# Routed-output hand-off before the gathers: per-ring store counts computed on the device, and the order in which the pool queue gathers the groups

A Trainium2 kernel in raw Bass, reviewed for correctness before it was run.

## The reference

~~~python
import numpy as np
import jax
import jax.numpy as jnp
def _softmax(x, axis=-1):
    return jax.nn.softmax(x, axis=axis)
def _gelu(x):
    return jax.nn.gelu(x, approximate=True)
def _silu(x):
    return jax.nn.silu(x)
def _sigmoid(x):
    return jax.nn.sigmoid(x)
def _layernorm(x, axis=-1, eps=1e-05):
    m = jnp.mean(x, axis=axis, keepdims=True)
    v = jnp.var(x, axis=axis, keepdims=True)
    return (x - m) / jnp.sqrt(v + eps)
def _scatter_add(tgt, idx, src, axis=0):
    return tgt.at[idx].add(src)
def _segment_sum(src, seg, n):
    return jax.ops.segment_sum(src, seg, n)
kernel_name = 'mk_macaron_d1_jaxref_r4_055775'
def setup_inputs(seed: int=0):
    np.random.seed(seed)
    _w = jnp.asarray
    def _L0_attn_setup():
        import jax, jax.numpy as jnp
        import numpy as np
        D_MODEL = 256
        D_STATE = 16
        D_CONV = 4
        EXPAND = 2
        D_INNER = D_MODEL * EXPAND
        B_SZ = 2
        SEQ = 1024
        key = jax.random.key(seed)
        ks = jax.random.split(key, 11)
        rn = lambda i, shape, scale=1.0: jax.random.normal(ks[i], shape, jnp.float32) * scale
        return {'x': rn(0, (B_SZ, SEQ, D_MODEL)), 'W_in': rn(1, (D_MODEL, D_INNER), D_MODEL ** (-0.5)), 'b_in': rn(2, (D_INNER,), 0.01), 'conv_w': rn(3, (D_INNER, 1, D_CONV), 0.1), 'conv_b': rn(4, (D_INNER,), 0.01), 'A': rn(5, (D_STATE, D_STATE), 0.1), 'Bp': rn(6, (D_STATE,)), 'Cp': rn(7, (D_STATE,)), 'Dp': rn(8, (1,)), 'W_out': rn(9, (D_INNER, D_MODEL), D_INNER ** (-0.5)), 'b_out': rn(10, (D_MODEL,), 0.01)}
    _L0_attn_in = _L0_attn_setup()
    def _L0_ffn_setup():
        import jax, jax.numpy as jnp
        import numpy as np
        B, S, H, F, E = (1, 512, 256, 512, 8)
        def _swiglu(x, wg, wu, wd):
            return jax.nn.silu(x @ wg.T) * (x @ wu.T) @ wd.T
        key = jax.random.key(seed)
        ks = jax.random.split(key, 8)
        sc = 1.0 / np.sqrt(H)
        scf = 1.0 / np.sqrt(F)
        return {'hidden_states': jax.random.normal(ks[0], (B, S, H), jnp.float32), 'gate_w': jax.random.normal(ks[1], (E, H), jnp.float32) * sc, 'shared_gate': jax.random.normal(ks[2], (F, H), jnp.float32) * sc, 'shared_up': jax.random.normal(ks[3], (F, H), jnp.float32) * sc, 'shared_down': jax.random.normal(ks[4], (H, F), jnp.float32) * scf, 'r_gate': jax.random.normal(ks[5], (E, F, H), jnp.float32) * sc, 'r_up': jax.random.normal(ks[6], (E, F, H), jnp.float32) * sc, 'r_down': jax.random.normal(ks[7], (E, H, F), jnp.float32) * scf}
    _L0_ffn_in = _L0_ffn_setup()
    _d = {'L0_attn_x': _L0_attn_in['x'], 'L0_attn_W_in': _L0_attn_in['W_in'], 'L0_attn_b_in': _L0_attn_in['b_in'], 'L0_attn_conv_w': _L0_attn_in['conv_w'], 'L0_attn_conv_b': _L0_attn_in['conv_b'], 'L0_attn_A': _L0_attn_in['A'], 'L0_attn_Bp': _L0_attn_in['Bp'], 'L0_attn_Cp': _L0_attn_in['Cp'], 'L0_attn_Dp': _L0_attn_in['Dp'], 'L0_attn_W_out': _L0_attn_in['W_out'], 'L0_attn_b_out': _L0_attn_in['b_out'], 'L0_ffn_gate_w': _L0_ffn_in['gate_w'], 'L0_ffn_shared_gate': _L0_ffn_in['shared_gate'], 'L0_ffn_shared_up': _L0_ffn_in['shared_up'], 'L0_ffn_shared_down': _L0_ffn_in['shared_down'], 'L0_ffn_r_gate': _L0_ffn_in['r_gate'], 'L0_ffn_r_up': _L0_ffn_in['r_up'], 'L0_ffn_r_down': _L0_ffn_in['r_down']}
    _x0 = _d['L0_attn_x']
    _d['L0_attn_x'] = jax.random.normal(jax.random.fold_in(jax.random.key(seed), 1), (2, 2048, 256), dtype=_x0.dtype)
    del _x0
    return _d
def reference(L0_attn_x, L0_attn_W_in, L0_attn_b_in, L0_attn_conv_w, L0_attn_conv_b, L0_attn_A, L0_attn_Bp, L0_attn_Cp, L0_attn_Dp, L0_attn_W_out, L0_attn_b_out, L0_ffn_gate_w, L0_ffn_shared_gate, L0_ffn_shared_up, L0_ffn_shared_down, L0_ffn_r_gate, L0_ffn_r_up, L0_ffn_r_down):
    def _L0_attn_ref(x, W_in, b_in, conv_w, conv_b, A, Bp, Cp, Dp, W_out, b_out):
        import jax, jax.numpy as jnp
        import numpy as np
        D_MODEL = 256
        D_STATE = 16
        D_CONV = 4
        EXPAND = 2
        D_INNER = D_MODEL * EXPAND
        B_SZ = 2
        SEQ = 1024
        Bsz, S, _ = x.shape
        d_inner = W_in.shape[1]
        u = x @ W_in + b_in
        u = u.transpose(0, 2, 1)
        u = jax.lax.conv_general_dilated(u, conv_w, window_strides=(1,), padding=[(D_CONV - 1, 0)], dimension_numbers=('NCH', 'OIH', 'NCH'), feature_group_count=d_inner) + conv_b[None, :, None]
        u = u.transpose(0, 2, 1)
        At = jnp.tanh(A)
        def step(h, u_t):
            h = jnp.einsum('ij,bdj->bdi', At, h) + u_t[..., None] * Bp
            y = jnp.einsum('j,bdj->bd', Cp, h) + Dp[0] * u_t
            return (h, y)
        h0 = jnp.zeros((Bsz, d_inner, Bp.shape[0]), x.dtype)
        _, ys = jax.lax.scan(step, h0, u.transpose(1, 0, 2))
        y = jax.nn.silu(ys.transpose(1, 0, 2))
        return y @ W_out + b_out
    def _L0_ffn_ref(hidden_states, gate_w, shared_gate, shared_up, shared_down, r_gate, r_up, r_down):
        import jax, jax.numpy as jnp
        import numpy as np
        B, S, H, F, E = (1, 512, 256, 512, 8)
        def _swiglu(x, wg, wu, wd):
            return jax.nn.silu(x @ wg.T) * (x @ wu.T) @ wd.T
        b, s, h = hidden_states.shape
        x = hidden_states.reshape(-1, h)
        shared_out = _swiglu(x, shared_gate, shared_up, shared_down)
        logits = x @ gate_w.T
        top_id = jnp.argmax(logits, axis=-1)
        score = jax.nn.sigmoid(jnp.max(logits, axis=-1))
        xs = x * score[:, None]
        def body(acc, ws):
            wg, wu, wd, e = ws
            xe = jnp.where((top_id == e)[:, None], xs, 0.0)
            return (acc + _swiglu(xe, wg, wu, wd), None)
        acc0 = jnp.zeros_like(x)
        routed_out, _ = jax.lax.scan(body, acc0, (r_gate, r_up, r_down, jnp.arange(E)))
        return (shared_out + routed_out).reshape(b, s, h)
    x = L0_attn_x
    x = x + 0.5 * _L0_ffn_ref(_layernorm(x, axis=-1), L0_ffn_gate_w, L0_ffn_shared_gate, L0_ffn_shared_up, L0_ffn_shared_down, L0_ffn_r_gate, L0_ffn_r_up, L0_ffn_r_down)
    x = x + _L0_attn_ref(_layernorm(x, axis=-1), L0_attn_W_in, L0_attn_b_in, L0_attn_conv_w, L0_attn_conv_b, L0_attn_A, L0_attn_Bp, L0_attn_Cp, L0_attn_Dp, L0_attn_W_out, L0_attn_b_out)
    x = x + 0.5 * _L0_ffn_ref(_layernorm(x, axis=-1), L0_ffn_gate_w, L0_ffn_shared_gate, L0_ffn_shared_up, L0_ffn_shared_down, L0_ffn_r_gate, L0_ffn_r_up, L0_ffn_r_down)
    return x
_drawn_inputs = setup_inputs
def setup_inputs(seed=0):
    import zlib
    import numpy as np
    out = dict(_drawn_inputs(seed))
    spreads = {}
    factors = {'L0_attn_b_in': 5.005, 'L0_attn_b_out': 4.562}
    for name, (base, spread) in spreads.items():
        noise = np.random.default_rng([zlib.crc32(name.encode()), seed]).standard_normal(out[name].shape)
        drawn = base * np.exp(spread * noise) if base else spread * noise
        out[name] = jnp.asarray(drawn.astype(out[name].dtype))
    for name, factor in factors.items():
        out[name] = (out[name] * factor).astype(out[name].dtype)
    return out
~~~

## The kernel before

This version passed the check below.

Parts that the change does not touch are left out, as marked.

~~~python
from contextlib import ExitStack
import concourse.bass as bass
from concourse import mybir
F32 = mybir.dt.float32
F32R = mybir.dt.float32r
BF16 = mybir.dt.bfloat16
I32 = mybir.dt.int32
ALU = mybir.AluOpType
ACT = mybir.ActivationFunctionType
AX = mybir.AxisListType
P = 128
LN_EPS = 1e-5
def build(nc, x, w_routed, w_shared, gate_w, w_in, w_out, vecs, b_in, b_out, ssm_a, ssm_bc, ssm_d, out):
    T, H = x.shape
    E, _, W = w_routed.shape
    C = w_in.shape[2]
    N = ssm_a.shape[0]
    KB = H // P
    FB = W // (2 * KB * P + H)
    F = FB * P
    CB = C // P
    GT = 4
    GN = GT * P
    NT = T // P
    NG = NT // GT
    NB = 2
    GB = NG // NB
    NH = NG // 2
    NS = NT + E - 1
    RING = 3
    ROW_RING = 5
    assert NS % RING == 0 and W == 2 * KB * F + FB * H and GT == CB == FB
    UP0, DN0 = KB * F, 2 * KB * F
    ZERO_STORES = -(-NS // (2 * GT))
    CH = 2 * P
    NC = GB * GN // CH
    FH = KB * P
    RG = 32
    xt = x.rearrange("(t p) h -> p t h", p=P)
    ot = out.rearrange("(t p) h -> p t h", p=P)
    xs_dram = nc.dram_tensor("xs_sorted", (NS * P, H), F32, kind="Internal").ap()
    ys_dram = nc.dram_tensor("ys_sorted", (NS * P, H), F32, kind="Internal").ap()
    xt_dram = nc.dram_tensor("xT_kept", (NG * P, KB * GN), F32, kind="Internal").ap()
# ... lines 44 to 46 left out
    k_dram = nc.dram_tensor("k_padded", (1, P + CH), F32, kind="Internal")
    s_dram = nc.dram_tensor("step_response", (NC, CH), F32, kind="Internal")
    with ExitStack() as ctx:
        def sb(name, shape, dt, stack=ctx):
            return stack.enter_context(nc.sbuf_tensor(name, shape, dt))
        def sem(name):
            return ctx.enter_context(nc.semaphore(name))
# ... lines 54 to 65 left out
        ident = sb("ident", [P, P], F32)
        anti = sb("anti", [P, P], F32)
        upper = sb("upper", [P, P], BF16)
        ones = sb("ones", [P, P], BF16)
        ones_r = sb("ones_r", [P, P], F32R)
        gw_f = sb("gw_f", [P, KB, RG], F32)
        tt_hi = sb("tt_hi", [P, CH], F32R)
        tt_lo = sb("tt_lo", [P, CH], F32R)
        va = sb("va", [P, 2, P], F32R)
        vb = sb("vb", [P, 2, P], F32R)
        qq = sb("qq", [P, P], F32R)
        oo = sb("oo", [P, CH], F32R)
        neg1 = sb("neg1", [1, P], F32)
        bo_hl = sb("bo_hl", [P, H], F32R)
        HH = sb("HH", [P, NB, FH], F32R)
        vec = sb("vec", [P, CB, 5], F32)
        stats = sb("stats", [P, 4, GT, 6], F32)
        mv = sb("mv", [P, NG + 2, GT, 2], F32)
        ve = sb("ve", [P, 4, GT], F32)
        rstd = sb("rstd", [P, NG + 2, GT], F32)
        shift = sb("shift", [P, NG + 2, GT], F32)
        rscale = sb("rscale", [P, NG, GT], F32)
        halo = sb("halo", [P, 4, CB, 3], F32)
        edge = sb("edge", [P, 4, CB, 3], F32)
        mhalf = sb("mhalf", [P, GT], F32)
        lg = sb("lg", [P, NT, RG], F32)
        mx = sb("mx", [P, NT], F32)
        score = sb("score", [P, NT], F32)
        pos = sb("pos", [P, NT], I32)
        slot_e = sb("slot_e", [1, NS], I32)
        after_e = sb("after_e", [1, E], I32)
        shp = [P, NT, E]
        eq = sb("eq", shp, F32)
        oh = sb("oh", shp, BF16)
        pfx = sb("pfx", [P, 2, NT, E], F32)
        cum = sb("cum", [P, E, NT], F32)
        within = sb("within", [P, E, NT], F32)
        pref = sb("pref", [P, 1, E], F32)
        thr = sb("thr", [P, 1, NT], F32)
        sidx = sb("sidx", [1, NS, 1], F32)
        cmp_t = sb("cmp_t", [P, E, NT], F32)
        m2 = sb("m2", [P, NT], F32)
        ne = sb("ne", [P, 4, E], F32)
        se = sb("se", [1, NS, E - 1], F32)
        sef = sb("sef", [1, NS], F32)
        A2 = sb("A2", [N, 2 * N], F32)
        bc = sb("bc", [N, 2], F32)
        dd = sb("dd", [NC, 1], F32)
        PQ = sb("PQ", [N, 2, 2, N], F32)
        At = sb("At", [N, N], F32)
        VO = sb("VO", [N, 2, CH], F32)
        SS = sb("SS", [N, CH], F32)
        GS = sb("GS", [N, 1 + NC], F32)
        CP = sb("CP", [N, NC], F32)
        RS = sb("RS", [N, P], F32)
        QR = sb("QR", [N, P], F32)
        OQ = sb("OQ", [N, CH], F32)
        VR = sb("VR", [P, 2, P], F32)
        QF = sb("QF", [P, P], F32)
        ST = sb("ST", [NC, CH], F32)
        kpad = sb("kpad", [1, P + CH], F32)
        HV = sb("HV", [P, CH], F32)
# ... lines 128 to 135 left out
        final = ExitStack()
        yr = sb("yr", [P, (NT // GT - NH - 1) * GT, H], F32, final)
        final.close()
        spare = ExitStack()
# ... lines 140 to 163 left out
        def bank(name):
            return ctx.enter_context(nc.psum_tensor(name, [P, 512], F32))
        B = [bank(f"bank{i}") for i in range(8)]
        XT = B[0:2]
        LG = B[0]
        G2, U2, D2 = B[2:4], B[4:6], B[6:8]
        UB, ZB, OB, SB_ = B[2:4], B[4:6], B[6:8], B[1]
        PF = (B[0], G2[0])
        R1_LG = (D2[0],) * (FB + 1) + (G2[1], U2[1], G2[1])
        LAST_LG = D2[0]
# ... lines 174 to 246 left out
        s_d = sem("down_done")
        s_add = sem("shared_added")
        s_wraw = sem("wr_raw_loaded")
        s_wh = sem("wr_hi_done")
# ... lines 251 to 263 left out
        s_ye = sem("m_y_copied")
        s_yst = [sem(f"y_stored{j}") for j in range(RING)]
        s_ga = [sem(f"gathered{g}") for g in range(NG)]
        s_fad = sem("gathered_rows_added")
# ... lines 268 to 314 left out
        ORDER = ((0, 7, 1, 2, 4, 5, 6, 3), (6, 7, 0, 1, 2, 3, 4, 5))
        def group_of(n): return n % NB * GB + n // NB
        def n_of(g): return g % GB * NB + g // GB
        def half_groups(L, half): return ORDER[L][1:NH + 1] if half == 0 else ORDER[L][NH + 1:]
        def c_s(L, g): return L * NG + ORDER[L].index(g)
        def load_of(L, g): return ORDER[L].index(g) - 2
# ... lines 321 to 327 left out
        KEPT = (ORDER[0][2:], tuple(n_of(g) for g in ORDER[1][2:]))
# ... lines 329 to 335 left out
        ON_ACT = (1, 3, 4, 5)
        ON_DVE = (0, 2, 6, 7)
# ... lines 338 to 342 left out
        LATE = half_groups(1, 1)
        ADDED = [{}, {3: (LATE[0],)}, {2: (LATE[1],), FB: (LATE[2],)}]
        GATHERED = (6, 7, LATE[0], 0, LATE[1], 1, LATE[2], 2)
# ... lines 346 to 352 left out
        def _(pe):
# ... lines 354 to 416 left out
            def prefix(L, o):
# ... lines 418 to 420 left out
                pe.matmul(o[:, NT * E:2 * NT * E], ones[:, :], oh[:, :, :].rearrange("p t e -> p e t"),
                          start=False, stop=True, skip_group_check=True).then_inc(s_pf, 1)
            def shared_gu(L, g, fb, between=None):
                n = c_s(L, g)
                if fb == 0:
# ... lines 426 to 495 left out
            MXT, MG, MU, MHT, MY = B[0], B[2], B[3], B[4], B[6]
# ... lines 497 to 546 left out
            def routed_slots(L):
# ... lines 548 to 556 left out
                done = each * loops
                pe.wait_ge(s_add, 2 * (L * NG + NH + 1))
                with pe.Fori(0, loops) as h:
                    routed_steps(L, each * h + 1, RING * h, each)
# ... lines 561 to 615 left out
            def b_out_part(n):
                if n == 0:
                    pe.wait_ge(s_add, 2 * NG)
                else:
                    pe.wait_ge(s_x2, 2 * n)
# ... lines 621 to 752 left out
        def _(act):
# ... lines 754 to 815 left out
            MXT, MG, MHT, MY = B[0], B[2], B[4], B[6]
# ... lines 817 to 819 left out
            def m_y(L, s, j, use, fresh):
                act.wait_ge(s_slot, L * NS + s + 2)
                if not fresh:
                    act.wait_ge(s_yst[j], 16 * (L * (NS // RING) + use))
                act.activation(rows[:, GT + j, :], MY[:, 0:H], ACT.Copy, scale=0.5).then_inc(s_ye, 1)
            def routed_body(L, i, first=False, last=False):
# ... lines 826 to 1013 left out
            s_hi(0, 0, 0)
            ws_high(1, None)
            r1_copy(4)
            s_hi(0, 0, 1)
# ... lines 1018 to 1034 left out
        def _(dve):
# ... lines 1036 to 1053 left out
            def norm_apply(g):
# ... lines 1055 to 1057 left out
                for t in range(GT):
                    ins = dve.tensor_scalar(xg[:, g % 2, t, :], acc[:, g * GT + t, :],
                                            mv[:, g, t, 0:1], rstd[:, g, t:t + 1],
                                            ALU.subtract, ALU.mult)
                ins.then_inc(s_xn, 1)
            def ln2_stats(n):
                wait_apart(dve, s_ga[group_of(n)], 64)
                if n >= 2:
                    dve.wait_ge(s_xa, n - 1)
# ... lines 1067 to 1073 left out
            steps = [0]
            def chained(ins):
                steps[0] += 1
                ins.then_inc(s_rt, 1)
                dve.wait_ge(s_rt, steps[0])
            def choose(L):
                def b3(ap):
                    return ap.unsqueeze(2).to_broadcast([P, NT, E])
                dve.wait_ge(s_lgc, (L + 1) * NG)
                dve.wait_ge(s_const, 11)
                dve.tensor_reduce(mx[:, :], lg[:, :, 0:E], AX.X, ALU.max).then_inc(s_mx, 1)
                dve.wait_ge(s_mx, L + 1)
                chained(dve.tensor_tensor(eq[:, :, :], lg[:, :, 0:E], b3(mx[:, :]), ALU.is_equal))
                chained(dve.tensor_tensor(eq[:, :, :], eq[:, :, :], pref[:, :, :].to_broadcast([P, NT, E]), ALU.mult))
                chained(dve.tensor_reduce(m2[:, :], eq[:, :, :], AX.X, ALU.max))
                dve.tensor_tensor(oh[:, :, :], eq[:, :, :], b3(m2[:, :]), ALU.is_equal).then_inc(s_oh, 1)
            def slot_tables(L):
                dve.wait_ge(s_pfc, L + 1)
                def flat(ap):
                    return ap.rearrange("p e t -> p (e t)")
                chained(dve.tensor_tensor_scan(flat(cum[:, :, :]), flat(within[:, :, :]),
                                               pfx[:, 1, :, :].rearrange("p t e -> p (t e)"), 0.0, ALU.mult, ALU.add))
                chained(dve.tensor_tensor(cmp_t[:, :, :], cum[:, :, NT - 1:NT].to_broadcast([P, E, NT]),
                                       thr[:, :, :].to_broadcast([P, E, NT]), ALU.is_gt))
                chained(dve.tensor_reduce(ne[:, 3, :], cmp_t[:, :, :], AX.X, ALU.add))
                chained(dve.tensor_tensor_scan(ne[:, 0, :], within[:, 0, 1:E + 1], ne[:, 3, :], 0.0, ALU.mult, ALU.add))
                chained(dve.tensor_tensor(ne[:, 1, :], ne[:, 0, :], ne[:, 3, :], ALU.subtract))
                dve.tensor_scalar(ne[:, 2, :], ne[:, 1, :], float(P), None, ALU.mult).then_inc(s_cum, 1)
                dve.tensor_copy(after_e[:, :], ne[0:1, 0, :])
                return ne[:, 0, :]
            def slot_experts(src):
                chained(dve.tensor_tensor(se[:, :, :], sidx[:, :, :].to_broadcast([1, NS, E - 1]),
                                       src[0:1, 0:E - 1].unsqueeze(1).to_broadcast([1, NS, E - 1]), ALU.is_ge))
                chained(dve.tensor_reduce(sef[:, :], se[:, :, :], AX.X, ALU.add))
                dve.tensor_copy(slot_e[:, :], sef[:, :]).then_inc(s_tab, 1)
            def s_mult(L, g, fb):
                q = 4 * c_s(L, g) + fb
                dve.wait_ge(s_sg, q + 1)
                dve.wait_ge(s_u, q + 1)
                dve.tensor_tensor(hf[:, fb % 2, :], sg[:, fb % 2, :], U2[fb % 2][:, :],
                                  ALU.mult).then_inc(s_h, 1)
            def s_lo(L, g, fb):
                dve.wait_ge(s_hh, 4 * c_s(L, g) + fb + 1)
                lo(hT_lo[:, fb, :], hf[:, fb % 2, :], hT_hi[:, fb, :]).then_inc(s_hl, 1)
            def setup_response():
                dve.wait_ge(s_rsp, 1)
                dve.tensor_copy(kpad[:, P - 1:P - 1 + CH], B[0][0:1, 0:CH]).then_inc(s_rsv, 1)
                dve.tensor_copy(OQ[:, :], B[0][0:N, CH:2 * CH])
                dve.tensor_copy(QF[:, :], B[1][:, CH:CH + P])
                dve.tensor_copy(VR[:, :, :], B[1][:, 0:CH].rearrange("p (s m) -> p s m", s=2)).then_inc(s_rsv, 1)
                dve.wait_ge(s_rsv, 2)
                dve.tensor_tensor(kpad[:, P - 1:P], kpad[:, P - 1:P], dd[0:1, :], ALU.add).then_inc(s_rsv, 1)
            def setup_rows_lo():
                dve.wait_ge(s_flp, 2)
                dve.tensor_scalar(ST[:, :], B[1][0:NC, 0:CH], dd[:, :], None, ALU.add).then_inc(s_flv, 1)
                dve.wait_ge(s_fla, 1)
                ls = slice(3 * RG, 4 * RG)
                for s in range(2):
                    lo(va[:, s, RG:RG + N], B[0][:, s * P + RG:s * P + RG + N], va[:, s, RG:RG + N])
                    dve.memset(f32(vb[:, s, RG:2 * RG]), 0.0)
                lo(oo[ls, :], B[0][ls, CH:2 * CH], oo[ls, :]).then_inc(s_flv, 1)
            def setup_toeplitz_lo():
# ... lines 1136 to 1145 left out
            def add_shared(L, g, halves=(0, 1)):
                n = c_s(L, g)
                dve.wait_ge(s_scl, n + 1)
                for a in halves:
                    dve.wait_ge(s_d, 2 * n + a + 1)
                    half = acc[:, bass.ds(g * GT + 2 * a, 2), :]
                    dve.scalar_tensor_tensor(half, D2[a][:, :].rearrange("p (t h) -> p t h", t=2), 0.5, half,
                                             ALU.mult, ALU.add).then_inc(s_add, 1)
            def shared_group(L, half, i):
                groups = half_groups(L, half)
                g = groups[i]
                n = c_s(L, g)
                for fb in range(FB):
                    if half == 0:
                        for k in SCALED[i].get(fb, ()):
                            scale_rows(L, k)
                    if L == 1 and half == 1:
                        for row_group in ADDED[i].get(fb, ()):
                            add_rows(row_group)
                    if fb >= 2:
# ... lines 1166 to 1185 left out
                if half == 0:
                    for k in SCALED[i].get(FB, ()):
                        scale_rows(L, k)
                if L == 1 and half == 1:
                    for row_group in ADDED[i].get(FB, ()):
                        add_rows(row_group)
                    if g == LATE[-1]:
# ... lines 1193 to 1232 left out
            def add_rows(g):
                dve.wait_ge(s_ga[g], 2 * 16 * GT)
                if g != LATE[-1]:
                    dve.wait_ge(s_add, 2 * (c_s(1, g) + 1))
                dve.tensor_tensor(tiles(acc, g), tiles(acc, g), yr[:, bass.ds(LATE.index(g) * GT, GT), :],
                                  ALU.add).then_inc(s_fad, 1)
            def row_scales(L):
                dve.wait_ge(s_sc, L + 1)
                dve.tensor_tensor(rscale[:, :, :], rstd[:, 0:NG, :], score[:, :].rearrange("p (g t) -> p g t", t=GT),
                                  ALU.mult).then_inc(s_rsc, 1)
                dve.wait_ge(s_rsc, L + 1)
            def scale_rows(L, k):
# ... lines 1245 to 1249 left out
                for t in range(GT):
                    ins = dve.tensor_scalar(row_buffer(k)[:, t, :], acc[:, g * GT + t, :], mv[:, g, t, 0:1],
                                            rscale[:, g, t:t + 1], ALU.subtract, ALU.mult)
                ins.then_inc(s_scl, 1)
            def shared(L, half):
# ... lines 1255 to 1267 left out
            SCALED = ({}, {2: (5,), FB: (6,)}, {1: (7,)}, {})
            MXT, MU, MHT = B[0], B[3], B[4]
# ... lines 1270 to 1273 left out
            def routed_body(L, i, last=False):
                for j in range(RING):
                    s = i * RING + j
                    dve.wait_ge(s_msg, L * NS + s + 1)
                    dve.wait_ge(s_mu, L * NS + s + 1)
                    dve.tensor_tensor(hf[:, 0, :], sg[:, 0, :], MU[:, :], ALU.mult).then_inc(s_mh, 1)
                    if not (last and j == RING - 1):
                        m_x_lo(L, s + 1)
# ... lines 1282 to 1288 left out
            def w_in_bias():
                dve.wait_ge(s_csum, 1)
                for kb in range(KB):
                    ws = wio_raw[:, 0, kb * C:(kb + 1) * C]
                    dve.scalar_tensor_tensor(ws, B[7][:, :], -1.0 / H, ws, ALU.mult, ALU.add).then_inc(s_wfix, 1)
            def ln2_lo(n):
                dve.wait_ge(s_xnh, n + 1)
# ... lines 1296 to 1304 left out
            def taps(n, cb):
# ... lines 1306 to 1308 left out
                for k in (2, 1, 0):
# ... lines 1310 to 1312 left out
                    dve.scalar_tensor_tensor(vb_[:, d:GN], UB[cb % 2][:, 0:GN - d], vec[:, cb, k:k + 1], vb_[:, d:GN],
                                             ALU.mult, ALU.add).then_inc(s_tap if k else s_v, 1)
            def add_out(n, a):
                dve.wait_ge(s_o, 2 * n + a + 1)
                first = group_of(n) * GT + 2 * a
                half = acc[:, first:first + 2, :]
                dve.tensor_tensor(half, half, OB[a][:, :].rearrange("p (t h) -> p t h", t=2),
                                  ALU.add).then_inc(s_x2, 1)
            def attention():
                ln2_lo(1)
# ... lines 1323 to 1488 left out
        def _(pool):
# ... lines 1490 to 1494 left out
            def rsqrt(k, q, place, means=s_mv, added=s_ve, made=s_rs):
                wait_apart(pool, means, k + 1)
                pool.tensor_scalar(ve[:, q, :], mv[:, place, :, 1:2].squeeze(2), LN_EPS, None,
                                   ALU.add).then_inc(added, 1)
                pool.wait_ge(added, k + 1)
                pool.tensor_tensor(rstd[:, place, :], ve[:, q, :], mhalf[:, :], ALU.pow).then_inc(made, 1)
            def r1_rsqrt(g):
                q = g % 4
                rsqrt(k_r1(g), q, g)
                if g in ON_ACT:
                    a = ON_ACT.index(g)
                    pool.wait_ge(s_rs, k_r1(g) + 1)
                    pool.tensor_tensor(ve[:, q, :], mv[:, g, :, 0:1].squeeze(2), rstd[:, g, :],
                                       ALU.mult).then_inc(s_nb1a, 1)
                    pool.wait_ge(s_nb1a, a + 1)
                    pool.tensor_scalar(shift[:, g, :], ve[:, q, :], -1.0, 0.0, ALU.mult, ALU.add).then_inc(s_nb1, 1)
            def zero_slots(i):
                s0 = i * 2 * GT
                c = min(2 * GT, NS - s0)
                pool.dma_start(xs_slot[:, s0:s0 + c, :], zeros[:, 0:c, :]).then_inc(s_zero, 16)
            def ln2_rsqrt(n):
# ... lines 1516 to 1518 left out
                pool.tensor_tensor(ve[:, q, :], mv[:, p, :, 0:1].squeeze(2), rstd[:, p, :],
                                   ALU.mult).then_inc(s_nb2a, 1)
                pool.wait_ge(s_nb2a, n + 1)
                pool.tensor_scalar(shift[:, p, :], ve[:, q, :], -1.0, 1.0, ALU.mult, ALU.add).then_inc(s_nb2, 1)
            def ln3_rsqrt(n):
                q, p = 2 + n % 2, group_of(n)
                rsqrt(n, q, p, s_mv3, s_ve3, s_rs3)
                pool.wait_ge(s_rs3, n + 1)
                pool.tensor_tensor(ve[:, q, :], mv[:, p, :, 0:1].squeeze(2), rstd[:, p, :],
                                   ALU.mult).then_inc(s_nb3a, 1)
                pool.wait_ge(s_nb3a, n + 1)
                pool.tensor_scalar(shift[:, p, :], ve[:, q, :], -1.0, 0.0, ALU.mult, ALU.add).then_inc(s_nb3, 1)
            def conv_bias(i):
                for cb in range(CB):
                    if i > 0:
                        pool.wait_ge(s_vb, 4 * (2 * i - 1) + cb + 1)
                    pool.tensor_scalar(cbs[:, cb, :], step[:, i, :], vec[:, cb, 4:5], 0.0, ALU.mult,
                                       ALU.add).then_inc(s_cbs, 1)
            edges = [0]
            def edge_step(ins):
                edges[0] += 1
                ins.then_inc(s_edge, 1)
            def edge_bias(n):
                h = halo[:, (n - 2) % 4, :, :]
                pool.wait_ge(s_tap3, 4 * (n - 2) + CB)
                if n > 2:
                    pool.wait_ge(s_hc, n - 2)
                edge_step(pool.tensor_tensor(edge[:, 0, :, :], h, vec[:, :, 0:1].to_broadcast([P, CB, 3]), ALU.mult))
                edge_step(pool.tensor_tensor(edge[:, 1, :, 0:2], h[:, :, 1:3], vec[:, :, 1:2].to_broadcast([P, CB, 2]),
                                             ALU.mult))
                edge_step(pool.tensor_tensor(edge[:, 2, :, 0:1], h[:, :, 2:3], vec[:, :, 2:3], ALU.mult))
                edge_step(pool.tensor_tensor(edge[:, 3, :, :],
                                             step[:, n // 2, 0:3].unsqueeze(1).to_broadcast([P, CB, 3]),
                                             vec[:, :, 4:5].to_broadcast([P, CB, 3]), ALU.mult))
                pool.wait_ge(s_edge, edges[0])
                edge_step(pool.tensor_tensor(edge[:, 0, :, 0:2], edge[:, 0, :, 0:2], edge[:, 1, :, 0:2], ALU.add))
                pool.wait_ge(s_edge, edges[0])
                edge_step(pool.tensor_tensor(edge[:, 0, :, 0:1], edge[:, 0, :, 0:1], edge[:, 2, :, 0:1], ALU.add))
                pool.wait_ge(s_edge, edges[0])
                pool.wait_ge(s_vb, 4 * n)
                pool.wait_ge(s_cbs, 4 * (n // 2 + 1))
                pool.tensor_tensor(cbs[:, :, 0:3], edge[:, 0, :, :], edge[:, 3, :, :], ALU.add).then_inc(s_hc, 1)
            def add_bias(n, cb):
                pool.wait_ge(s_v, 4 * n + cb + 1)
# ... lines 1563 to 1565 left out
                vb_ = v[:, n % 2, cb, :]
                pool.tensor_tensor(vb_, vb_, cbs[:, cb, :], ALU.add).then_inc(s_vb, 1)
            def y_low(n, cb):
                pool.wait_ge(s_yh, 4 * n + cb + 1)
                pool.tensor_tensor(y_lo[:, cb, :], v[:, n % 2, cb, :], f32(y_hi[:, cb, :]),
                                   ALU.subtract).then_inc(s_yl, 1)
            def token_rows(L):
                pool.wait_ge(s_cum, L + 1)
                t3 = pfx[:, 0, :, :]
                counts = pfx[:, 1, :, :].rearrange("p t e -> p (t e)").rearrange("p (e t) -> p t e", e=E)
                row_step(pool.tensor_tensor(t3, t3, cum[:, :, :].rearrange("p e t -> p t e"), ALU.add))
                row_step(pool.tensor_tensor(t3, t3, counts, ALU.subtract))
                row_step(pool.tensor_tensor(t3, t3, ne[:, 2:3, :].to_broadcast([P, NT, E]), ALU.add))
                row_step(pool.tensor_tensor(t3, t3, oh[:, :, :], ALU.mult))
                d = E // 2
                while d >= 1:
                    row_step(pool.tensor_tensor(t3[:, :, 0:d], t3[:, :, 0:d], t3[:, :, d:2 * d], ALU.add))
                    d //= 2
                row_step(pool.tensor_copy(pos[:, :], t3[:, :, 0:1].squeeze(2)))
            def scatter(L):
                for k, g in enumerate(ORDER[L]):
                    pool.wait_ge(s_scl, L * NG + k + 1)
                    for t in range(GT):
                        tt = g * GT + t
                        pool.indirect_dma_start(
                            out=xs_dram, out_offset=bass.IndirectOffsetOnAxis(ap=pos[:, tt:tt + 1], axis=0),
                            in_=row_buffer(k)[:, t, :], in_offset=None).then_inc(s_sct[k % ROW_RING], 16)
                    if k in (1, 3, 5):
                        cut_part(L, k // 2)
# ... lines 1595 to 1603 left out
            def load_hi(L, e):
                pool.dma_start(wr_hi[:, e % 2, :], w_routed[e, :, :]).then_inc(s_wh, 16)
            def load_expert(L, e, free=None):
                load_raw(L, e)
                if free is not None:
                    wait_apart(pool, s_slot, free)
                load_hi(L, e)
# ... lines 1611 to 1620 left out
                pool.wait_ge(s_wraw, 16 * (k + 1))
                pool.wait_ge(s_wh, 16 * (k + 1))
                pool.tensor_tensor(wr_lo[:, e % 2, :], wr_raw[:, :], f32(wr_hi[:, e % 2, :]),
                                   ALU.subtract).then_inc(s_wl, 1)
            def route_rows(L):
                load_expert(L, 0)
                token_rows(L)
                scatter(L)
                if L == 0:
                    pool.wait_ge(s_wsl, 3)
                pool.wait_ge(s_hl, 4 * (L * NG + NH + 1))
                for k in range(NG - ROW_RING, NG):
                    if k % ROW_RING >= 2:
                        pool.wait_ge(s_sct[k % ROW_RING], 64 * (row_uses(L, k) + 1))
                cut_expert(L, 1)
            def experts(L):
                pool.wait_ge(s_tab, L + 1)
                for e in range(2, E):
                    end = pool.value_load(after_e[0:1, e - 2:e - 1], min_val=0, max_val=NS)
                    load_expert(L, e, end + (L * NS + 1))
                    cut_expert(L, e)
            def gather(g, s):
                for t in range(GT):
                    gather_tile(g, t, s)
            def gather_tile(g, t, s):
                tt = g * GT + t
                pool.indirect_dma_start(
                    out=acc[:, tt, :], out_offset=None, in_=ys_dram,
                    in_offset=bass.IndirectOffsetOnAxis(ap=pos[:, tt:tt + 1], axis=0),
                    compute_op=ALU.add).then_inc(s, 16)
            def y_all_stored(L):
                for j in range(RING):
                    pool.wait_ge(s_yst[j], 16 * (NS // RING) * (L + 1))
            def pstep(ins, n):
                ins.then_inc(s_const, 1)
                pool.wait_ge(s_const, n)
            pool.memset(mhalf[:, :], -0.5)
            pool.memset(ident[:, :], 0.0).then_inc(s_zid, 1)
            pool.wait_ge(s_zid, 1)
            pstep(pool.affine_select(ident[:, :], ident[:, :], pattern=[[-1, P]], compare_op=ALU.not_equal,
                                     fill=1.0, base=0, channel_multiplier=1), 1)
            pstep(pool.memset(anti[:, :], 0.0), 2)
            pstep(pool.affine_select(anti[:, :], anti[:, :], pattern=[[1, P]], compare_op=ALU.not_equal,
                                     fill=1.0, base=-(P - 1), channel_multiplier=1), 3)
            pstep(pool.memset(zeros[:, :, :], 0.0), 4)
            pool.memset(f32(ones_r[:, :]), 1.0)
            pool.memset(neg1[:, :], -1.0)
            pool.memset(f32(bo_hl[:, :]), 0.0)
            pool.memset(ones[:, :], 1.0)
            pstep(pool.memset(upper[:, :], 0.0), 5)
            pstep(pool.affine_select(upper[:, :], upper[:, :], pattern=[[-1, P]], compare_op=ALU.is_ge,
                                     fill=1.0, base=0, channel_multiplier=1), 6)
            pstep(pool.iota(pref[:, :, :].rearrange("p a e -> p (a e)"), pattern=[[-1, E]], base=E,
                            channel_multiplier=0, allow_small_or_imprecise_dtypes=True), 7)
            pstep(pool.iota(thr[:, :, :].rearrange("p a e -> p (a e)"), pattern=[[P, NT]], base=0,
                            channel_multiplier=0, allow_small_or_imprecise_dtypes=True), 8)
            pstep(pool.memset(thr[:, :, 0:1], -1.0), 9)
            pool.memset(within[:, :, :], 1.0)
            pstep(pool.iota(sidx[:, :, :].rearrange("p a e -> p (a e)"), pattern=[[1, NS]], base=0,
                            channel_multiplier=0, allow_small_or_imprecise_dtypes=True), 10)
            pstep(pool.memset(within[:, :, 0:1], 0.0), 11)
            for g in range(NG - 1):
                r1_rsqrt(g)
            for i in range(ZERO_STORES - 1):
                zero_slots(i)
            r1_rsqrt(NG - 1)
            zero_slots(ZERO_STORES - 1)
            pool.wait_ge(s_zero, 16 * ZERO_STORES)
            route_rows(0)
            experts(0)
            pool.wait_ge(s_wl, E)
            pool.dma_start(wio_raw[:, 0, :], w_in.rearrange("p k c -> p (k c)")).then_inc(s_wio, 16)
            pool.dma_start(wio_raw[:, 1, :], w_out.rearrange("p k c -> p (k c)")).then_inc(s_wio, 16)
            pool.dma_start(bi_f[:, :], b_in).then_inc(s_wio, 16)
            y_all_stored(0)
            pool.wait_ge(s_ye, NS)
            pool.wait_ge(s_sst, 16)
            pool.dma_start(step[:, :, :].rearrange("p i t -> p (i t)"),
                           bass.AP(s_dram, 0, [[0, P], [1, GB * GN]])).then_inc(s_step, 16)
            gather(0, s_ga[0])
            gather(NH, s_ga[NH])
            gather(1, s_ga[1])
            ln2_rsqrt(0)
            ln2_rsqrt(1)
            pool.wait_ge(s_add, 2 * (c_s(0, NH + 1) + 1))
            gather(NH + 1, s_ga[NH + 1])
            pool.wait_ge(s_step, 16)
            conv_bias(0)
            gather(2, s_ga[2])
            ln2_rsqrt(2)
            pool.wait_ge(s_add, 2 * (c_s(0, NH + 2) + 1))
            gather(NH + 2, s_ga[NH + 2])
            for n in range(NG + 4):
                if live(n - 2):
                    y_low(n - 2, 3)
                if live(n - 3):
                    ln3_rsqrt(n - 3)
                if live(n - 1):
                    y_low(n - 1, 0)
                    add_bias(n - 1, 2)
                if live(n + 2) and n > 0:
                    ln2_rsqrt(n + 2)
                if live(n - 1):
                    y_low(n - 1, 1)
                    add_bias(n - 1, 3)
                if 1 <= n <= GT:
                    gather_tile(NG - 1, n - 1, s_ga[NG - 1])
                if live(n) and n >= 2:
                    if n % 2 == 0:
                        conv_bias(n // 2)
                    edge_bias(n)
                if live(n - 1):
                    y_low(n - 1, 2)
                if live(n):
                    add_bias(n, 0)
                    add_bias(n, 1)
                if n == 0:
                    pool.wait_ge(s_add, 2 * NG)
                    gather(3, s_ga[3])
            route_rows(1)
            experts(1)
            y_all_stored(1)
            pool.wait_ge(s_add, 2 * (NG + NH + 1))
            for g in GATHERED:
                if g not in LATE:
                    gather(g, s_ga[g])
                    continue
                for t in range(GT):
                    pool.indirect_dma_start(
                        out=yr[:, LATE.index(g) * GT + t, :], out_offset=None, in_=ys_dram,
                        in_offset=bass.IndirectOffsetOnAxis(ap=pos[:, g * GT + t:g * GT + t + 1], axis=0)
                    ).then_inc(s_ga[g], 16)
        @block.sync
        def _(sp):
            for g in range(NG):
                sp.dma_start(tiles(acc, g), tiles(xt, g)).then_inc(s_x[g], 16)
                if g == 0:
                    sp.dma_start(ws_raw[:, 0:DN0], w_shared[:, 0:DN0]).then_inc(s_wsraw[0], 16)
                if g == 2:
                    sp.dma_start(ws_raw[:, DN0:W], w_shared[:, DN0:W]).then_inc(s_wsraw[1], 16)
            def slot_load(L, s, j):
                sp.dma_start(rows[:, j, :], xs_slot[:, bass.ds(s, 1), :].squeeze(1)).then_inc(s_xsl[j], 16)
            def slot_store(L, s, j):
                sp.wait_ge(s_ye, L * NS + s + 1)
                sp.dma_start(ys_slot[:, bass.ds(s, 1), :].squeeze(1), rows[:, GT + j, :]).then_inc(s_yst[j], 16)
            def routed_slots(L):
                for k in range(NG - ROW_RING, NG):
                    sp.wait_ge(s_sct[k % ROW_RING], 64 * (row_uses(L, k) + 1))
                for j in range(RING):
                    slot_load(L, j, j)
                ahead(L, 0, first=True)
                with sp.Fori(1, NS // RING - 1) as i:
# ... lines 1773 to 1775 left out
            def ahead(L, i, first=False):
                for j in range(RING):
# ... lines 1778 to 1780 left out
                    if not (first and j == 0):
                        slot_store(L, s - 1, (j - 1) % RING)
            def keep(f, i, src, g):
                sp.wait_ge(s_xf, 2 * f + 2)
                sp.dma_start(xt_kept[:, g, :], src[:, :, :].rearrange("p k n -> p (k n)")).then_inc(s_xc[i % 2], 16)
            def kept_load(L, i):
                g = ORDER[L][i + 2]
# ... lines 1788 to 1821 left out
            for g in GATHERED[:6]:
                if g in LATE:
                    sp.wait_ge(s_fad, added(g))
                else:
                    sp.wait_ge(s_ga[g], 2 * 16 * GT)
                sp.dma_start(tiles(ot, g), tiles(acc, g)).then_inc(s_out, 16)
            g = LATE[-1]
            for a in range(2):
                first = g * GT + 2 * a
                sp.wait_ge(s_add, 2 * c_s(1, g) + a + 1)
                sp.dma_start(ot[:, first:first + 2, :], acc[:, first:first + 2, :]).then_inc(s_out, 16)
            g = GATHERED[-1]
            sp.wait_ge(s_ga[g], 2 * 16 * GT)
            sp.dma_start(tiles(ot, g), tiles(acc, g)).then_inc(s_out, 16)
            sp.wait_ge(s_out, 16 * (NG + 1))
def kernel(L0_attn_x, L0_attn_W_in, L0_attn_b_in, L0_attn_conv_w, L0_attn_conv_b, L0_attn_A, L0_attn_Bp,
# ... lines 1838 to 1849 left out
    A = np.asarray(L0_attn_A)
    cw = np.asarray(L0_attn_conv_w)[:, 0, :]
    per_channel = np.concatenate([cw, np.asarray(L0_attn_conv_b)[:, None]], axis=1)
    arrays = {
        "x": x.reshape(nb * s, h),
# ... lines 1855 to 1859 left out
        "vecs": blocks(per_channel),
        "b_in": np.asarray(L0_attn_b_in)[None, :],
        "b_out": np.asarray(L0_attn_b_out)[None, :],
        "ssm_a": np.concatenate([A, A.T], axis=1),
        "ssm_bc": np.stack([np.asarray(L0_attn_Bp), np.asarray(L0_attn_Cp)], axis=1),
        "ssm_d": np.repeat(np.asarray(L0_attn_Dp)[None, :], 8, axis=0),
    }
    arrays = {k: np.ascontiguousarray(a) for k, a in arrays.items()}
    nc = bacc.Bacc("TRN2", target_bir_lowering=False, num_devices=1)
    aps = {k: nc.dram_tensor(k, a.shape, mybir.dt.from_np(a.dtype), kind="ExternalInput").ap()
           for k, a in arrays.items()}
    out = nc.dram_tensor("out", (nb * s, h), F32, kind="ExternalOutput").ap()
# ... lines 1872 to 1875 left out
~~~

## The change

Only slots that hold tokens are ever gathered, so the pool queue need not wait for the stores of empty trailing slots. The vector engine counts, per ring position, how many of the 39 slots are used, scales the count by 16 and leaves it in `y_need`. The pool loads these counts into registers and waits on each `s_yst[j]` only that far. With the wait shortened, the first gathers move ahead of the `step` load, groups 2 and 7 are gathered early, and the four tiles of group 3 are spread over trips 1 to 3 of the attention loop.

~~~diff
--- before.py
+++ after.py
@@ -92,8 +92,9 @@
         mx = sb("mx", [P, NT], F32)
         score = sb("score", [P, NT], F32)
         pos = sb("pos", [P, NT], I32)
         slot_e = sb("slot_e", [1, NS], I32)
+        y_need = sb("y_need", [1, RING], I32)
         after_e = sb("after_e", [1, E], I32)
         shp = [P, NT, E]
         eq = sb("eq", shp, F32)
         oh = sb("oh", shp, BF16)
@@ -1101,8 +1102,15 @@
                 dve.tensor_scalar(ne[:, 2, :], ne[:, 1, :], float(P), None, ALU.mult).then_inc(s_cum, 1)
                 dve.tensor_copy(after_e[:, :], ne[0:1, 0, :])
                 return ne[:, 0, :]
             def slot_experts(src):
+                each = NS // RING
+                used = se[:, :, :].rearrange("p s e -> p (s e)")[:, 0:NS].rearrange("p (j k) -> p j k", j=RING)
+                chained(dve.tensor_tensor(used, src[0:1, E - 1:E].unsqueeze(1).to_broadcast([1, RING, each]),
+                                          sidx[:, :, :].rearrange("p (k j) a -> p j (k a)", j=RING), ALU.is_gt))
+                chained(dve.tensor_reduce(sef[:, 0:RING], used, AX.X, ALU.add))
+                chained(dve.tensor_scalar(sef[:, 0:RING], sef[:, 0:RING], 16.0, None, ALU.mult))
+                chained(dve.tensor_copy(y_need[:, :], sef[:, 0:RING]))
                 chained(dve.tensor_tensor(se[:, :, :], sidx[:, :, :].to_broadcast([1, NS, E - 1]),
                                        src[0:1, 0:E - 1].unsqueeze(1).to_broadcast([1, NS, E - 1]), ALU.is_ge))
                 chained(dve.tensor_reduce(sef[:, :], se[:, :, :], AX.X, ALU.add))
                 dve.tensor_copy(slot_e[:, :], sef[:, :]).then_inc(s_tab, 1)
@@ -1647,11 +1655,14 @@
                 pool.indirect_dma_start(
                     out=acc[:, tt, :], out_offset=None, in_=ys_dram,
                     in_offset=bass.IndirectOffsetOnAxis(ap=pos[:, tt:tt + 1], axis=0),
                     compute_op=ALU.add).then_inc(s, 16)
-            def y_all_stored(L):
+            LAST_ROWS = {1: (0, 1), 2: (2,), 3: (3,)}
+            def rows_stored(L):
+                most = 16 * (NS // RING)
                 for j in range(RING):
-                    pool.wait_ge(s_yst[j], 16 * (NS // RING) * (L + 1))
+                    need = pool.value_load(y_need[0:1, j:j + 1], min_val=0, max_val=most)
+                    pool.wait_ge(s_yst[j], need + (L * most + 1))
             def pstep(ins, n):
                 ins.then_inc(s_const, 1)
                 pool.wait_ge(s_const, n)
             pool.memset(mhalf[:, :], -0.5)
@@ -1691,23 +1702,24 @@
             pool.wait_ge(s_wl, E)
             pool.dma_start(wio_raw[:, 0, :], w_in.rearrange("p k c -> p (k c)")).then_inc(s_wio, 16)
             pool.dma_start(wio_raw[:, 1, :], w_out.rearrange("p k c -> p (k c)")).then_inc(s_wio, 16)
             pool.dma_start(bi_f[:, :], b_in).then_inc(s_wio, 16)
-            y_all_stored(0)
+            rows_stored(0)
+            gather(0, s_ga[0])
+            gather(NH, s_ga[NH])
+            gather(1, s_ga[1])
             pool.wait_ge(s_ye, NS)
             pool.wait_ge(s_sst, 16)
             pool.dma_start(step[:, :, :].rearrange("p i t -> p (i t)"),
                            bass.AP(s_dram, 0, [[0, P], [1, GB * GN]])).then_inc(s_step, 16)
-            gather(0, s_ga[0])
-            gather(NH, s_ga[NH])
-            gather(1, s_ga[1])
+            gather(2, s_ga[2])
+            gather(NG - 1, s_ga[NG - 1])
             ln2_rsqrt(0)
             ln2_rsqrt(1)
             pool.wait_ge(s_add, 2 * (c_s(0, NH + 1) + 1))
             gather(NH + 1, s_ga[NH + 1])
             pool.wait_ge(s_step, 16)
             conv_bias(0)
-            gather(2, s_ga[2])
             ln2_rsqrt(2)
             pool.wait_ge(s_add, 2 * (c_s(0, NH + 2) + 1))
             gather(NH + 2, s_ga[NH + 2])
             for n in range(NG + 4):
@@ -1722,10 +1734,12 @@
                     ln2_rsqrt(n + 2)
                 if live(n - 1):
                     y_low(n - 1, 1)
                     add_bias(n - 1, 3)
-                if 1 <= n <= GT:
-                    gather_tile(NG - 1, n - 1, s_ga[NG - 1])
+                for t in LAST_ROWS.get(n, ()):
+                    if n == 1 and t == 0:
+                        pool.wait_ge(s_add, 2 * NG)
+                    gather_tile(3, t, s_ga[3])
                 if live(n) and n >= 2:
                     if n % 2 == 0:
                         conv_bias(n // 2)
                     edge_bias(n)
@@ -1733,14 +1747,11 @@
                     y_low(n - 1, 2)
                 if live(n):
                     add_bias(n, 0)
                     add_bias(n, 1)
-                if n == 0:
-                    pool.wait_ge(s_add, 2 * NG)
-                    gather(3, s_ga[3])
             route_rows(1)
             experts(1)
-            y_all_stored(1)
+            rows_stored(1)
             pool.wait_ge(s_add, 2 * (NG + NH + 1))
             for g in GATHERED:
                 if g not in LATE:
                     gather(g, s_ga[g])
~~~

## The check

The check is the build for the chip, then a run in the instruction-level simulator with its race detector on. The run must end, and the outputs must be finite and agree with the reference within bounds. The ways it can end:

A. it passes
B. a data race: two accesses to the same memory (SBUF, PSUM or DRAM) that nothing orders, a PSUM bank conflict among them
C. a semaphore race: a wait that different increments can meet, or an increment or clear that is not ordered with a wait and can change what the wait sees
D. deadlock or hang: instructions wait on each other for ever, whether the build finds the cycle, the simulator stops, or the run times out
E. NaN or inf turns up in an output or on the way
F. wrong values: finite, but they differ from the reference by more than the check allows
G. a read of memory that was never written or still holds another tile's data, or an access out of bounds
H. the build refuses the kernel: no space, an operand or instruction that the hardware rules do not allow, or a check of the builder such as low-precision accumulation
I. the chip stops the program with an error

## The review, before the run

Sizes: NT=32, E=8, NS=39, RING=3, so each `s_yst[j]` gets 13 stores per layer. That is 13·16 = 208, which is `most`.

**Dynamic store wait (least trusted).** `pool.wait_ge(s_yst[j], need + (L * most + 1))`.
- `need` is 16·n_j, where n_j is the number of slots s ≡ j (mod 3) with s < U, and U is `src[E-1]`.
- The replaced wait was `16 * (NS // RING) * (L + 1)`. `m_y` waits for `16 * (L * (NS // RING) + use)`. Neither carries an offset, so n_j finished stores leave exactly 208L + 16·n_j.
- The added 1 therefore asks for part of store n_j+1. The similar `end + (L * NS + 1)` fits `s_slot`, whose waits are `L * NS + s + 2`. `s_yst` has no such bias.
- If n_j = 13, layer 0 waits for 209 while the semaphore stops at 208. The next increments belong to layer 1, whose rows need this pool queue to go on. In layer 1 the wait is 417 against a final 416. Either case blocks for ever.
- n_0 = ceil(U/3), so n_0 = 13 once U ≥ 37. U is the sum over experts of max(1, ceil(count/128)), with 4096 tokens in total. With spread remainders U centres on 36; U ≥ 37 has a chance near 0.26 per layer, so about 0.45 over two layers.
- At U = 36 every ring waits for 193, which the 13th store meets. The wait then covers all stores and nothing breaks.

**Stores no longer covered.** At U = 35, ring 2 has n_2 = 11 and waits for 177, so slot 38 may still be storing.
- The gathers name all of `ys_dram`, but `pos` reaches only rows below 128·U. A detector that follows real rows sees no overlap.
- Reuse of `rows[:, GT + j, :]` by `m_y` itself in layer 1 is guarded by its own wait unless `fresh` is set. If `fresh` also holds for layer 1, the old full wait was the missing order.
- The `step` load still follows `s_ye >= NS`. That covers the copies, not the last stores' reads, and matters only if `step` overlays `rows`.

**y_need ordering.** All four new vector steps are `chained`, and `s_tab` is raised afterwards. `experts(L)` waits `s_tab >= L + 1` before `rows_stored(L)`, so the read is ordered. The layer-1 rewrite follows layer-0 gathers issued after the loads. Safe.

**Scratch and shapes.** `used` is the first 39 elements of `se`, viewed [1,3,13], and is consumed before `se` is rewritten. `sef[:, 0:RING]` is copied out before the full reduce. `sidx` is viewed [1,3,13] with strides 1 and 3; merging `(k a)` is legitimate because a = 1, with a small risk that the builder objects. Values up to 208 are exact in fp32 and int32.

**Early gathers.** ORDER[0] = (0,7,1,2,4,5,6,3). PE waits for `s_add >= 10` before the slot loop, so groups 0, 7, 1, 2 and 4 have their shared part before the stores that `rows_stored(0)` waits on. Gathering 2 and 7 early is safe. Groups 5 and 6 keep their `s_add` waits.

**Group 3.** `LAST_ROWS` issues tiles 0,1 / 2 / 3 at n = 1, 2, 3, after `pool.wait_ge(s_add, 2 * NG)`. `ln2_rsqrt(6)` comes at n = 4, so `s_ga[3]` can reach 64. Previously group 7 finished at n = 4, ahead of `ln2_rsqrt(7)` at n = 5; this is the same spacing one trip earlier. Every `s_ga` still totals 64 per layer.

**Pool DMA depth.** Layer 1 already queues 32 gathers without a wait between them, so the larger early batch is no new load.

**Numerics.** The arithmetic on outputs is unchanged; only gather timing moves.

Chances: A 0.32, B 0.09, C 0.03, D 0.48, E 0.01, F 0.02, G 0.01, H 0.04, I 0.00.

Forecast: D.

## The result

The version failed with a semaphore race.

~~~text
SemaphoreRace: Pool (I-9243) waits for semaphore $206 y_stored0 >= 193, which can be met part-way through SP (I-10298) (incremented it to 144), SP (I-10298) (incremented it to 160), SP (I-10298) (incremented it to 176), SP (I-10298) (incremented it to 192), SP (I-10318) (incremented it to 208): on hardware the wait may pass before all of it has landed.
~~~

## The repair

A later version passed the same check. Against the failing version:

~~~diff
--- before.py
+++ after.py
@@ -1654,20 +1654,20 @@
                 tt = g * GT + t
                 pool.indirect_dma_start(
                     out=acc[:, tt, :], out_offset=None, in_=ys_dram,
                     in_offset=bass.IndirectOffsetOnAxis(ap=pos[:, tt:tt + 1], axis=0),
                     compute_op=ALU.add).then_inc(s, 16)
             LAST_ROWS = {1: (0, 1), 2: (2,), 3: (3,)}
             def rows_stored(L):
                 most = 16 * (NS // RING)
                 for j in range(RING):
-                    need = pool.value_load(y_need[0:1, j:j + 1], min_val=0, max_val=most)
-                    pool.wait_ge(s_yst[j], need + (L * most + 1))
+                    need = pool.value_load(y_need[0:1, j:j + 1], min_val=16 * (NT // RING), max_val=most)
+                    wait_apart(pool, s_yst[j], need + L * most)
             def pstep(ins, n):
                 ins.then_inc(s_const, 1)
                 pool.wait_ge(s_const, n)
             pool.memset(mhalf[:, :], -0.5)
             pool.memset(ident[:, :], 0.0).then_inc(s_zid, 1)
             pool.wait_ge(s_zid, 1)
             pstep(pool.affine_select(ident[:, :], ident[:, :], pattern=[[-1, P]], compare_op=ALU.not_equal,
                                      fill=1.0, base=0, channel_multiplier=1), 1)
             pstep(pool.memset(anti[:, :], 0.0), 2)
~~~

## Why

The fault is the constant in one line: `pool.wait_ge(s_yst[j], need + (L * most + 1))`.

Each store of a routed slot does `.then_inc(s_yst[j], 16)`. After n finished stores of a layer the semaphore therefore stands at 16·n plus 208 per earlier layer, since `most` is 16·13 = 208. `need` is also a multiple of 16, because the vector engine scales the slot count by 16.0 before copying it to `y_need`. Adding 1 puts every wait one step past a boundary between stores, whatever the input.

The message fits this exactly.
- It names `y_stored0 >= 193`. With L = 0 that is 192 + 1, so `need` is 192. L = 1 would require `need` = -16, so this is the layer-0 wait.
- `need` = 192 means ring 0 has 12 used slots. Slots go to rings as s mod 3, so ceil(U/3) = 12 and U is 34, 35 or 36.
- The twelfth store takes the semaphore to 192 and the thirteenth to 208. The value 193 lies inside the thirteenth store's increment of 16.

A DMA's 16 arrives in parts, so 193 does not mark the end of any store. The Trainium skill's page "DMA: Bandwidth & Descriptors" says that only the full increment means the data has landed, and that an intermediate value does not tell which bytes have. Of the 208 increments that the thirteen stores make, up to 15 may still be missing when the wait passes. The checker rejects the wait for that reason.

The same constant has a second effect. If a ring has 13 used slots (U ≥ 37 for ring 0), the waits become 209 and 417, against 208 after layer 0 and 416 after layer 1. That would block. It is not run.

The repair's `wait_apart(pool, s_yst[j], need + L * most)` drops the 1. The targets become 16·n_j and 208 + 16·n_j, each the exact total at the end of a store, and at most 208 and 416. `need` counts every slot below U, and U gives each expert all the slots its tokens take, so every row that `pos` can name is covered, provided the stores of one ring land in order. This takes away the misplaced target and the unreachable one too.

The same hunk makes two more changes. `min_val=16 * (NT // RING)` declares at least 160. That bound is true: 4096 tokens in slots of 128 rows need at least 32 slots, so each ring has at least 10. With `min_val=0` and no added 1, the declared layer-0 range would include a wait for 0, which waits for nothing. The other change is `wait_ge` to `wait_apart`, whose body is left out above.

The count in `slot_experts`, the moved gathers and `LAST_ROWS` are untouched by the repair's hunk, and the repaired version passes with them unchanged.

The evidence does not settle whether dropping the 1 alone would pass, because the three changes were run together. Nor does it show why the message lists five stores, 144 to 208, rather than only the last. The order from one store of a ring to the next rests on `m_y`, where what the callers pass for `use` and `fresh` is left out.

## On a chip

At the value reported the harm on a chip may be nil: if `m_y` holds back store 13 until store 12 has fully landed, reaching 193 implies that the twelve needed stores are complete; if stores of one ring overlap, the skill's page "DMA: Bandwidth & Descriptors" says a count can be filled by a later DMA's early completions, and the gather could then read stale rows. With a ring of 13 used slots the wait for 209 could never be met and the kernel would hang; this rests on the code's arithmetic and is not run.

## The review in hindsight

The review named the right line and cause. It said that the added 1 "asks for part of store n_j+1" and that `s_yst` has no such bias, but it chose D and gave C only 0.03.

The step that went wrong is "At U = 36 every ring waits for 193, which the 13th store meets. The wait then covers all stores and nothing breaks." It treats the store's 16 as one jump. The wait can be met by a single increment of the thirteenth store, so it does not cover that store. The same slip passed over the 177 it worked out for U = 35.

Comparing 193 with the values the semaphore has when a store ends, 192 and 208, would have shown a race before any run. It needed no estimate of U: `need` is a multiple of 16, so `need + 1` never is, and by the same rule every input that does not hang should be rejected.

The hang at 13 used slots is correct arithmetic, but it depends on the input, and the review itself put U ≥ 37 at about 0.26 per layer. A fault that shows for every U up to 36 should have outranked it. The reasons given for the gather order, the `y_need` ordering and group 3 were not contradicted: those lines stayed as they were and the repaired version passed.

## What to carry to other kernels

When a wait on a DMA semaphore is computed at run time, check that every value it can take is a whole multiple of 16 and equals the total at the end of some store, and check too whether a later DMA on the same semaphore can start before that total is reached, since its early increments can fill the count. An offset of 1 that suits a semaphore counted in single steps falls inside a DMA's increment, and at the top count it can ask for more than will ever arrive. Check the reported value, the smallest and the largest separately, since one wrong constant can be a race at one count and a hang at another.
